# A change to a kernel

A Trainium2 kernel in raw Bass. Each change is traced through the code before it is run; then its result is given, and at the end why.

## The inputs

From the reference program:

~~~python
kernel_name = 'mk_xattn_ffn_d2_seqx_r8_c3dc7c'
~~~

The reference program's inputs, by name, type and shape:

~~~text
x: float32 [8, 128, 512]
ctx_4096: float32 [8, 128, 512]
L0_xattn_Wq: float32 [1536, 512]
L0_xattn_Wk: float32 [384, 512]
L0_xattn_Wv: float32 [384, 512]
L0_xattn_Wo: float32 [512, 1536]
L0_ffn_gate_w: float32 [512, 8]
L0_ffn_up_w: float32 [512, 1024]
L0_ffn_down_w: float32 [1024, 512]
L0_ffn_fc1_w: float32 [512, 256]
L0_ffn_fc2_w: float32 [256, 512]
L0_ffn_expert_w: float32 [256, 256]
L0_ffn_ln_gamma: float32 [512]
L0_ffn_ln_beta: float32 [512]
L1_xattn_Wq: float32 [512, 4096]
L1_xattn_bq: float32 [4096]
L1_xattn_Wkv: float32 [512, 2048]
L1_xattn_bkv: float32 [2048]
L1_xattn_Wo: float32 [4096, 512]
L1_xattn_bo: float32 [512]
L1_ffn_W: float32 [512, 512]
L1_ffn_b: float32 [512]
L1_ffn_A: float32 [512, 32]
L1_ffn_Bmat: float32 [32, 512]
L1_ffn_LiMEs: float32 [8, 32]
~~~

## The kernel

This version passes the check below. Parts that the changes do not touch are left out, as marked.

~~~python
from contextlib import ExitStack
import numpy as np
import concourse.bass as bass
from concourse import mybir
F32 = mybir.dt.float32
F32R = mybir.dt.float32r
ALU = mybir.AluOpType
ACT = mybir.ActivationFunctionType
AX = mybir.AxisListType
RMAX = bass.bass_isa.ReduceOp.max
P = 128
NB = 8
HID = 512
KT = HID // P
TOK = NB * P
HALF = TOK // 2
G = 4
NE = 8
RANK = 32
LN_EPS = 1e-5
class Attention:
    def __init__(self, name, kv_heads, hd, sources, bias, kv0, q0, o0, halves, tail=None):
        self.name, self.kv_heads, self.hd, self.sources, self.bias = name, kv_heads, hd, sources, bias
# ... lines 24 to 28 left out
        self.tiles = 3 if hd == 96 else G
        self.q_uses = self.tiles * 2
        self.kv_uses = sources * 4
        self.proj = self.q_uses + self.kv_uses
        self.evacs = self.proj // 2
        self.v_groups = sources
        self.double = sources == 1
        self.q_steps = [(3, 4), (), (5,)] if sources == 2 else [(4,), (5,), (6, 7)]
        early = min(self.kv_uses, 6)
        self.ahead = [("kv", u) for u in range(early)] + [("q", u) for u in range(self.tiles)]\
            + [("kv", u) for u in range(early, self.kv_uses)]
        n = len(self.ahead)
        self.ahead_steps = [self.ahead[:n // 2], self.ahead[n // 2:n * 3 // 4], self.ahead[n * 3 // 4:]]
        order = []
# ... lines 43 to 55 left out
        self.orders = {False: order, True: own}
        self.bank = {use: order.index(use) % 4 for use in order}
        self.last_bank = {use: own.index(use) % 4 for use in own}
    def score_bank(self, b, last):
        return (self.last_bank if last else self.bank)["s", b]
    def place(self, kind, u):
        return self.ahead.index((kind, u)) if (kind, u) in self.ahead else len(self.ahead) + u - self.tiles
    def by_act(self, kind, u):
        return self.place(kind, u) % 2 == 0
    def projected(self, it, kind, u):
        return it * self.proj + self.place(kind, u) + 1
    def evacuated(self, it, kind, u):
        return it * self.evacs + self.place(kind, u) // 2 + 1
    def wait_bank(self, pe, S, it, kind, n, q_drained=-1, last=False, drained=None):
        order = self.orders[last]
        first = order.index((kind, n))
        for at in range(max(first, 4), first + (self.score_banks if kind == "s" else 1)):
# ... lines 73 to 98 left out
        self.o_hi_done = sem(f"{prefix}_o_hi_done")
        self.o_lo_done = sem(f"{prefix}_o_lo_done")
# ... lines 101 to 138 left out
class Ffn1Sems:
    def __init__(self, sem, prefix):
# ... lines 141 to 144 left out
        self.allmax = sem(f"{prefix}_allmax")
        self.exp = sem(f"{prefix}_exp")
        self.w = sem(f"{prefix}_w")
        self.wT = sem(f"{prefix}_wT")
        self.wT_evac = sem(f"{prefix}_wT_evac")
        self.pmix = sem(f"{prefix}_pmix")
        self.zp = sem(f"{prefix}_zp")
        self.H = sem(f"{prefix}_H")
        self.H_added = sem(f"{prefix}_H_added")
        self.delta = sem(f"{prefix}_delta")
        self.done = sem(f"{prefix}_done")
        self.b_added = sem(f"{prefix}_b_added")
def build_program(nc, A, out):
    L0 = Attention("L0", 4, 96, 2, False, kv0=0, q0=0, o0=0, halves=0,
# ... lines 159 to 165 left out
    EXPERT = L0.kv_heads
    UP = EXPERT + 1
    FC2 = L0.kv_heads
    DOWN = FC2 + 1
    F1_A = L1.kv0 + L1.kv_heads
    F1_W = L1.q0 + L1.kv_heads
    with ExitStack() as ctx:
        def sb(name, shape, dt=F32, stack=ctx):
            return stack.enter_context(nc.sbuf_tensor(name, shape, dt))
        def sem(name):
            return ctx.enter_context(nc.semaphore(name))
# ... lines 177 to 186 left out
        o_hi, o_lo = sb("o_hi", [P, 2048], F32R), sb("o_lo", [P, 2048], F32R)
# ... lines 188 to 217 left out
            beta = sb("beta", [P, HID], stack=st)
        with ExitStack() as st:
            ZH = RANK + NE
            zT = sb("zT", [ZH, TOK], stack=st)
            zp = sb("zp", [RANK, TOK], stack=st)
            wT = sb("wT", [NE, HALF], stack=st)
            b_mat = sb("b_mat", [RANK, HID], stack=st)
            limes = sb("limes", [NE, RANK], stack=st)
            pick = sb("pick", [ZH, 2 * NE], stack=st)
            z_bias = sb("z_bias", [ZH, 1], stack=st)
            b_bc = sb("b_bc", [P, HID], stack=st)
            AC = HALF // P
            hd = sb("hd", [P, 2, AC, NE], stack=st)
            absmax = sb("absmax", [P, 2], stack=st)
            allmax = sb("allmax", [P, 2], stack=st)
            lg = [sb(f"lg{i}", [P, AC, NE], stack=st) for i in range(8)]
            row = [sb(f"row{i}", [P, AC], stack=st) for i in range(6)]
            top8b = sb("top8b", [P, AC, 8], stack=st)
        work = ctx.enter_context(nc.psum_tensor("work", [P, 4, 512], F32))
        pt = ctx.enter_context(nc.psum_tensor("pt", [P, 2, 512], F32))
        ov = ctx.enter_context(nc.psum_tensor("ov", [P, 512], F32))
        yb = ctx.enter_context(nc.psum_tensor("yb", [P, 512], F32))
        y2 = [yb, ov]
        logitsT = relu[:, :, :].rearrange("p a t -> p (a t)")
        d2 = [ov[:, :], pt[:, 1, :]]
        def o_buf(L, part, b):
            if L.double and b % 2:
                return (pT_hi, pT_lo)[part][:, 1, :].rearrange("p (g q) -> p g q", g=G)
            return (oT_hi, oT_lo)[part][:, :, :]
        ov_heads = ov[:, :].rearrange("p (g q) -> p g q", g=G)
# ... lines 248 to 261 left out
        def o_parts(L):
            if L.tiles == G:
                return [((slice(0, L.hd),), (slice(0, L.hd),))]
            third = L.hd // 3
            return [((slice(0, L.hd), slice(0, 3)), (slice(0, L.hd), slice(0, 3)))]\
                + [((slice(L.hd, P), t), (slice(third * t, third * (t + 1)), 3)) for t in range(3)]
        def y_buf(L, b):
            return pt[:, 1, :] if L.double and b % 2 else yb[:, :]
# ... lines 270 to 282 left out
        ffn1_loaded = sem("ffn1_loaded")
# ... lines 284 to 288 left out
        o_loaded, o_hi_done, o_lo_done = sem("o_loaded"), sem("o_hi_done"), sem("o_lo_done")
# ... lines 290 to 294 left out
        S0, S1 = AttentionSems(sem, "L0"), AttentionSems(sem, "L1")
        N = [NormSems(sem, "ln0", 4, ()),
# ... lines 297 to 299 left out
        NA = NormSems(sem, "ln_acc", NB, ())
        f0 = Ffn0Sems(sem, "f0")
        bo_added = sem("bo_added")
        f1 = Ffn1Sems(sem, "f1")
        block = ctx.enter_context(nc.Block())
        @block.sync
        def _(sp):
            def load(raw, src, loaded, lo_done, n):
                sp.wait_ge(lo_done, n)
                sp.dma_start(raw, src).then_inc(loaded, 16)
            def load_q(it):
                tiles = q_raw[:, 0:1536].rearrange("p (k t c) -> p k t c", k=KT, c=P)
                heads = A["l0_q"][it].rearrange("p (k c) -> p k c", k=KT)
                third = heads[:, :, 3 * L0.hd:4 * L0.hd].rearrange("p k (t c) -> p k t c", t=3)
                for k in range(KT):
                    sp.dma_start(tiles[:, k, :, 0:L0.hd], heads[:, k, 0:3 * L0.hd].rearrange("p (t c) -> p t c", t=3))\
                        .then_inc(q_loaded if k == KT - 1 else q_parts_loaded, 16)
                    sp.dma_start(tiles[:, k, :, L0.hd:P], third[:, k, :, :]).then_inc(q_parts_loaded, 16)
            sp.dma_start(kv_raw[:, 0:768], A["l0_kv"][0]).then_inc(kv_loaded, 16)
            for k in range(KT):
                sp.dma_start(qT[:, k, :], A["ctxT"][:, k, :]).then_inc(c_loaded[k], 16)
            sp.dma_start(x[:, 0:4, :], A["x"][0:4].rearrange("b t d -> t b d")).then_inc(x_loaded[0], 16)
            sp.dma_start(ident[:, :], A["ident"]).then_inc(const_loaded, 16)
            sp.dma_start(gate_raw[:, :, :], A["gate"]).then_inc(const_loaded, 16)
            sp.dma_start(x[:, 4:8, :], A["x"][4:8].rearrange("b t d -> t b d")).then_inc(x_loaded[1], 16)
            load_q(0)
            sp.dma_start(o_raw[:, 0:1536], A["l0_o"][0]).then_inc(o_loaded, 16)
            sp.dma_start(bo_bc[:, :], A["bo"]).then_inc(bo_loaded, 16)
            with sp.Fori(1, L0.kv_heads) as it:
                load(kv_raw[:, 0:768], A["l0_kv"][it], kv_loaded, kv_lo_done, it)
                sp.wait_ge(q_lo_done, it)
                load_q(it)
                load(o_raw[:, 0:1536], A["l0_o"][it], o_loaded, o_lo_done, it)
            load(kv_raw[:, 0:1024], A["fc1"], kv_loaded, kv_lo_done, FC1)
            load(q_raw[:, 0:512], A["expert"], q_loaded, q_lo_done, EXPERT)
            load(o_raw[:, 0:1024], A["fc2"], o_loaded, o_lo_done, FC2)
            sp.wait_ge(S0.y_done, L0.kv_heads * NB)
            sp.wait_ge(S0.o_lo_done, L0.kv_heads * NB)
            sp.dma_start(gamma[:, :], A["gamma"]).then_inc(ffn0_loaded, 16)
            sp.dma_start(beta[:, :], A["beta"]).then_inc(ffn0_loaded, 16)
            load(q_raw[:, :], A["up"][0], q_loaded, q_lo_done, UP)
            load(o_raw[:, :], A["down"][0], o_loaded, o_lo_done, DOWN)
            load(q_raw[:, :], A["up"][1], q_loaded, q_lo_done, UP + 1)
            load(kv_raw[:, 0:1030], A["l1_kv"][0], kv_loaded, kv_lo_done, L1.kv0)
            load(o_raw[:, :], A["down"][1], o_loaded, o_lo_done, DOWN + 1)
            load(q_raw[:, :], A["l1_q"][0], q_loaded, q_lo_done, L1.q0)
            load(o_raw[:, :], A["l1_o"][0], o_loaded, o_lo_done, L1.o0)
            with sp.Fori(1, L1.kv_heads) as it:
                load(kv_raw[:, 0:1030], A["l1_kv"][it], kv_loaded, kv_lo_done, it + L1.kv0)
                load(q_raw[:, :], A["l1_q"][it], q_loaded, q_lo_done, it + L1.q0)
                load(o_raw[:, :], A["l1_o"][it], o_loaded, o_lo_done, it + L1.o0)
            load(kv_raw[:, 0:KT * ZH], A["A"], kv_loaded, kv_lo_done, F1_A)
            load(q_raw[:, :], A["W"], q_loaded, q_lo_done, F1_W)
            sp.wait_ge(S1.scores_done, L1.kv_heads * NB)
            for dst, src in ((b_mat, "Bmat"), (limes, "LiMEs"), (pick, "pick"), (b_bc, "b"), (z_bias, "z_bias")):
                sp.dma_start(dst[:, :], A[src]).then_inc(ffn1_loaded, 16)
            for b in range(NB):
                sp.wait_ge(f1.done, b + 1)
                sp.dma_start(out[b], x[:, b, :]).then_inc(out_stored, 16)
            sp.wait_ge(out_stored, 16 * NB)
        @block.tensor
        def _(pe):
            def product(dst, pairs, first=True, last=True):
                n = len(pairs)
                for k, ((l_hi, l_lo), (r_hi, r_lo)) in enumerate(pairs):
                    pe.matmul(dst, l_hi, r_hi, start=first and k == 0, stop=False)
                    pe.matmul(dst, l_hi, r_lo, start=False, stop=False)
                    mm = pe.matmul(dst, l_lo, r_hi, start=False, stop=last and k == n - 1)
                return mm
            def weights(hi, lo, width, at, n):
                return [(hi[:, k * width + at:k * width + at + n], lo[:, k * width + at:k * width + at + n])
                        for k in range(KT)]
            def columns(hi, lo, at, n):
                return [(hi[:, k, at:at + n], lo[:, k, at:at + n]) for k in range(KT)]
            def project(L, S, it, kind, u, bank_free=None):
                if u == 0:
                    if kind == "kv":
                        pe.wait_ge(kv_lo_done, it + (L.kv0 + 1))
                    else:
                        pe.wait_ge(q_lo_done, it + (L.q0 + 1))
                if bank_free:
                    pe.wait_ge(*bank_free)
                else:
                    L.wait_bank(pe, S, it - 1 if (kind, u) in L.ahead else it, kind, u)
                if kind == "kv":
                    half = u // 2 % 2
                    hi, lo = (cT_hi, cT_lo) if u // 4 == 0 else (xT_hi, xT_lo)
                    w = weights(kv_hi, kv_lo, 2 * L.hd, u % 2 * L.hd, L.hd)
                else:
                    half = u // L.tiles
                    hi, lo = xT_hi, xT_lo
                    w = weights(q_hi, q_lo, L.tiles * P, u % L.tiles * P, P)
                rows = L.hd if kind == "kv" else P
                product(work[0:rows, L.bank[kind, u], :], list(zip(w, columns(hi, lo, half * HALF, HALF))))\
                    .then_inc(S.proj_done, 1)
            def transpose_v(L, S, it, g):
                if g:
                    pe.wait_ge(S.v_lo_done, it * L.v_groups + g)
                else:
                    pe.wait_ge(S.dve_evac, L.evacuated(it, "kv", 3))
                    if L.double:
                        pe.wait_ge(S.max_done, it * NB + 1)
                for j in range(8):
                    mm = pe.transpose(pt[:, j // 4, j % 4 * P:j % 4 * P + L.hd],
                                      vT[0:L.hd, (8 * g + j) * P:(8 * g + j + 1) * P], ident[0:L.hd, 0:L.hd])
                mm.then_inc(S.vt_done, 1)
            def scores(L, S, it, b, norm=None):
                if b == 0:
                    pe.wait_ge(S.act_evac, it * L.evacs + (len(L.ahead) + 1) // 2)
                    pe.wait_ge(S.dve_evac, it * L.evacs + len(L.ahead) // 2)
                if b == 4:
                    pe.wait_ge(S.act_evac, L.evacuated(it, "q", L.q_uses - 2))
                    pe.wait_ge(S.dve_evac, L.evacuated(it, "q", L.q_uses - 1))
                L.wait_bank(pe, S, it, "s", b, L.q_uses - 1 if b == 4 else -1, norm is not None, norm and {"x": norm.lo})
                bank = L.score_bank(b, norm is not None)
                dst = work[:, bank:bank + L.score_banks, :].rearrange("p a (g k) -> p (a g) k", k=L.keys)
                for g in range(G):
                    mm = pe.matmul(dst[:, g, :], qT[0:L.hd, g, b * P:(b + 1) * P],
                                   kT[0:L.hd, b * L.keys:(b + 1) * L.keys], start=True, stop=True)
                mm.then_inc(S.scores_done, 1)
            def transpose_p(L, S, it, b):
                pe.wait_ge(S.norm_done, it * NB + (b + 1))
                if b == 0:
                    pe.wait_ge(S.v_lo_done, (it + 1) * L.v_groups)
                for c in range(L.sources):
                    for g in range(G):
                        mm = pe.transpose(pt[:, c, g * P:(g + 1) * P],
                                          prob[:, b % 2, g * L.keys + c * P:g * L.keys + (c + 1) * P],
                                          ident[:, :])
                    mm.then_inc(S.pt_done, 1)
            def values(L, S, it, b):
                if b:
                    pe.wait_ge(S.o_lo_done, it * NB + b)
                for c in range(L.sources):
                    pe.wait_ge(S.pt_lo_done, (it * NB + b) * L.sources + (c + 1))
                    at = (c * NB + b) * L.hd
                    mm = product(ov[0:L.hd, :], [((v_hi[:, at:at + L.hd], v_lo[:, at:at + L.hd]),
                                                  (pT_hi[:, c, :], pT_lo[:, c, :]))], c == 0, c == L.sources - 1)
                mm.then_inc(S.pv_done, 1)
            def output(L, S, it, b, tiles=None):
                tiles = tiles or range(L.tiles)
                if tiles[0] == 0:
                    if b == 0:
                        pe.wait_ge(o_lo_done, it + (L.o0 + 1))
                    before = 2 if L.double else 1
                    if b >= before:
                        pe.wait_ge(S.y_added, it * NB + (b + 1 - before))
                    pe.wait_ge(S.o_lo_done, it * NB + (b + 1))
                mm = product(y_buf(L, b), [((o_buf(L, 0, b)[:, g, :], o_buf(L, 1, b)[:, g, :]),
                                            (o_hi[:, g * HID:(g + 1) * HID], o_lo[:, g * HID:(g + 1) * HID]))
                                           for g in tiles], tiles[0] == 0, tiles[-1] == L.tiles - 1)
                if tiles[-1] == L.tiles - 1:
                    mm.then_inc(S.y_done, 1)
            def attention_head(L, S, it, norm=None):
                if L.v_groups == 2:
                    transpose_v(L, S, it, 0)
                for i in range(NB + 3):
                    if i < 2:
                        scores(L, S, it, i)
                        for u in L.q_steps[i]:
                            project(L, S, it, "q", u)
                            if u == 4:
                                transpose_v(L, S, it, L.v_groups - 1)
                    elif i == 2:
                        transpose_p(L, S, it, 0)
                        project(L, S, it, "q", L.q_steps[2][0])
                        values(L, S, it, 0)
                        for u in L.q_steps[2][1:]:
# ... lines 468 to 517 left out
            def early_x(L, S, norm, b):
                L.wait_bank(pe, S, L.kv_heads - 1, "x", b, last=True, drained={**drained_by, "x": norm.lo})
                transpose_x(norm, b, ())
# ... lines 521 to 528 left out
            def big_h(b):
                if b == 0:
                    pe.wait_ge(q_lo_done, F1_W + 1)
                pe.wait_ge(N[3].lo, b + 1)
                L1.wait_bank(pe, S1, L1.kv_heads - 1, "h", b, last=True, drained=drained_by)
                product(work[:, L1.last_bank["h", b], :],
                        [((xT_hi[:, k, b * P:(b + 1) * P], xT_lo[:, k, b * P:(b + 1) * P]),
                          (q_hi[:, k * HID:(k + 1) * HID], q_lo[:, k * HID:(k + 1) * HID]))
                         for k in range(KT)]).then_inc(f1.H, 1)
            def attention(L, S, norm):
                with pe.Fori(0, L.kv_heads - 1) as it:
                    attention_head(L, S, it)
                attention_head(L, S, L.kv_heads - 1, norm)
# ... lines 542 to 551 left out
            def drained(n):
                pe.wait_ge(n.lo, NB)
# ... lines 554 to 568 left out
            def evac_of(L, S, kind, u):
                return (S.act_evac if L.by_act(kind, u) else S.dve_evac), L.evacuated(0, kind, u)
# ... lines 571 to 653 left out
            def z_half(half):
                if half == 0:
                    pe.wait_ge(kv_lo_done, F1_A + 1)
                pe.wait_ge(N[3].lo, 4 * half + 4)
                L1.wait_bank(pe, S1, L1.kv_heads - 1, "z", half, last=True, drained=drained_by)
                product(work[0:ZH, L1.last_bank["z", half], :],
                        list(zip(weights(kv_hi, kv_lo, ZH, 0, ZH), columns(xT_hi, xT_lo, half * HALF, HALF))))\
                    .then_inc(f1.z, 1)
            z_half(0)
            early_x(L1, S1, N[3], 6)
            big_h(2)
            early_x(L1, S1, N[3], 7)
            big_h(3)
            z_half(1)
            big_h(4)
            pe.wait_ge(ffn1_loaded, 80)
            pe.wait_ge(f1.z_evac, 2)
            pe.wait_ge(S1.y_added, L1.kv_heads * NB)
            small = pt[:, 0, 0:2 * AC * NE].rearrange("p (a c e) -> p a c e", a=2, c=AC)
            for c in range(AC):
                mm = pe.matmul(small[:, :, c, :], zT[:, 2 * P * c + 1:2 * P * (c + 1):2], pick[:, :],
                               start=True, stop=True)
            mm.then_inc(f1.small, 1)
            for b in range(5, NB):
                big_h(b)
            pe.wait_ge(f1.w, 1)
            for c in range(AC):
                mm = pe.transpose(pt[0:NE, 1, c * P:(c + 1) * P], lg[5][:, c, :], ident[:, :])
            mm.then_inc(f1.wT, 1)
            pe.wait_ge(f1.wT_evac, 1)
            pe.matmul(yb[0:RANK, :], limes[:, :], wT[:, :], start=True, stop=True).then_inc(f1.pmix, 1)
            for b in range(NB):
                pe.wait_ge(f1.zp, 1 if b < 4 else 2)
                if b >= 2:
                    pe.wait_ge(f1.done, b - 1)
                pe.matmul(d2[b % 2], zp[:, b * P:(b + 1) * P], b_mat[:, :], start=True, stop=True)\
                    .then_inc(f1.delta, 1)
        @block.scalar
        def _(act):
            def split_hi(hi, raw, start, end, rows, loaded, in_use, at, value):
                act.wait_ge(loaded, at * 16 + 16)
                if in_use is not None:
                    act.wait_ge(in_use, value)
                return act.activation(hi[0:rows, start:end], raw[0:rows, start:end], ACT.Copy)
            def copy_bias(at):
                act.wait_ge(kv_loaded, at * 16 + 16)
                act.activation(bias_now[:, 0:G], kv_raw[:, 1024:1024 + G], ACT.Copy, scale=L1.scale)
                act.activation(bias_now[:, G:G + 2], kv_raw[:, 1024 + G:1030], ACT.Copy).then_inc(bias_copied, 2)
            def evac_part(L, dst, src, col, scale):
                if L.bias:
                    return act.activation(dst, src, ACT.Identity, bias=bias_now[:, col:col + 1], scale=scale)
                return act.activation(dst, src, ACT.Copy, scale=scale)
            def evacuate(L, S, it, *uses):
                for kind, u in uses:
                    if L.by_act(kind, u):
                        act.wait_ge(S.proj_done, L.projected(it, kind, u))
                        bank = L.bank[kind, u]
                        if kind == "kv":
                            dst, col = kv_place(L, u)
                            evac_part(L, dst, work[0:L.hd, bank, :], G + col, 1.0).then_inc(S.act_evac, 1)
                        else:
                            t = u % L.tiles
                            for dst, rows in q_parts(L, t, u // L.tiles):
                                done = evac_part(L, qT[dst], work[rows, bank, :], t, L.scale)
                            done.then_inc(S.act_evac, 1)
            def evac_v(L, S, it, g):
                act.wait_ge(S.vt_done, it * L.v_groups + (g + 1))
                act.activation(v_hi[:, 8 * g * L.hd:8 * (g + 1) * L.hd].rearrange("p (j d) -> p j d", d=L.hd),
                               pt[:, :, :].rearrange("p a (j d) -> p (a j) d", d=P)[:, :, 0:L.hd], ACT.Copy)\
                    .then_inc(S.v_hi_done, 1)
            def pT_upper(L, S, it, b):
                for c in range(L.sources):
                    act.wait_ge(S.pt_done, (it * NB + b) * L.sources + (c + 1))
                    act.activation(pT_hi[:, c, :], pt[:, c, :], ACT.Copy).then_inc(S.pt_hi_done, 1)
            def oT_upper(L, S, it, b):
                act.wait_ge(S.pv_done, it * NB + (b + 1))
                for dst, src in o_parts(L):
                    copy = act.activation(o_buf(L, 0, b)[dst], ov_heads[src], ACT.Copy)
                copy.then_inc(S.o_hi_done, 1)
            def lin_hi(w):
                half, which, m = w // 4, w // 2 % 2, w % 2
                act.wait_ge(f0.lin, w + 1)
                act.activation(h_hi[:, 2 * which + m, half * HALF:(half + 1) * HALF], work[:, 2 * half + m, :], ACT.Copy)\
                    .then_inc(f0.lin_hi, 1)
            def head(L, S, it, norm, next_kv, next_q):
                if L.v_groups == 2:
                    evac_v(L, S, it, 0)
                for i in range(NB + 3):
                    if not L.double and i >= 4:
                        oT_upper(L, S, it, i - 3)
                    if norm is not None and not L.double and i == 6:
                        norm_hi(norm, 0)
                        norm_hi(norm, 1)
                    if i >= NB and norm is None:
                        evacuate(L, S, it + 1, *L.ahead_steps[i - NB])
                    b = i - 2
                    if i == (2 if L.double else 1) or 4 <= i < NB + 2:
                        pT_upper(L, S, it, max(b, 0))
                    if (i if L.double else i - 1) in (3, 4, 5):
                        next_weights(L, S, it, i if L.double else i - 1, norm, next_kv, next_q)
                    if i == 2:
                        evacuate(L, S, it, *[("q", u) for u in L.q_steps[2][:1]])
                    if i == 2 or L.double and 3 <= i < NB:
                        oT_upper(L, S, it, b)
                    if i == 2:
                        pT_upper(L, S, it, 1)
                    if i < NB:
                        act.wait_ge(S.max_done, it * NB + (i + 1))
                        bank = L.score_bank(i, norm is not None)
                        s = work[:, bank:bank + L.score_banks, :].rearrange("p a (g k) -> p (a g) k", k=L.keys)
                        for g in range(G):
                            e = act.activation(prob[:, i % 2, g * L.keys:(g + 1) * L.keys], s[:, g, :], ACT.Exp,
                                               bias=neg_max[:, i % 2, g:g + 1],
                                               accum_out=exp_sum[:, i % 2, g:g + 1])
                            if (g + 1) % (G // L.score_banks) == 0:
                                e.then_inc(S.exp_done, 1)
                    if i < 2:
                        evacuate(L, S, it, *[("q", u) for u in L.q_steps[i]])
                    if i == 0:
                        evac_v(L, S, it, L.v_groups - 1)
                        split_hi(o_hi, o_raw, 0, L.tiles * HID, P, o_loaded, S.scores_done, it + L.o0, it * NB + 1)\
                            .then_inc(o_hi_done, 1)
                    if norm is not None and 4 <= i < NB:
                        normalise_x(norm, i - 4, x[:, i - 4, :])
                    if norm is not None and L.double:
                        if i >= NB:
                            normalise_x(norm, i - 4, x[:, i - 4, :])
                        if i >= 5:
                            norm_hi(norm, i - 5)
                    elif norm is not None and i == NB:
                        norm_hi(norm, 2)
                        norm_hi(norm, 3)
                    if norm is not None and not L.double and i >= NB:
                        normalise_x(norm, i - 4, x[:, i - 4, :])
                        if i > NB:
                            norm_hi(norm, i - 5)
                            lin_hi(i - NB - 1)
                    if L.double and i in (NB, NB + 1):
                        oT_upper(L, S, it, b)
# ... lines 793 to 807 left out
            def attention(L, S, norm, next_kv, next_q, own_kv, own_q):
                with act.Fori(0, L.kv_heads - 1) as it:
                    head(L, S, it, None, own_kv, own_q)
                head(L, S, L.kv_heads - 1, norm, next_kv, next_q)
            def normalise_x(n, b, src, dst=None):
                act.wait_ge(n.shift, b + 1)
                if dst is None:
                    if b >= n.bufs:
                        act.wait_ge(n.t, b - n.bufs + 1)
                    dst = xn_buf(n, b)
                act.activation(dst, src, ACT.Identity, bias=minus_mean[:, b:b + 1], scale=rstd[:, b:b + 1])\
                    .then_inc(n.xn, 1)
            def norm_hi(n, b):
                act.wait_ge(n.t, b + 1)
                act.activation(xT_hi[:, :, b * P:(b + 1) * P], x_bank(n, b).rearrange("p (k t) -> p k t", k=KT),
                               ACT.Copy).then_inc(n.hi, 1)
# ... lines 824 to 890 left out
            norm_hi(N[2], 6)
            norm_hi(N[2], 7)
            attention(L1, S1, N[3], KT * ZH, 2048, 1024, 2048)
            normalise_x(N[3], NB - 1, x[:, NB - 1, :])
            norm_hi(N[3], 6)
            norm_hi(N[3], 7)
            act.wait_ge(f1.dve, 10)
            act.activation(lg[2][:, :, :], lg[1][:, :, :], ACT.Exp).then_inc(f1.exp, 1)
            act.wait_ge(f1.dve, 13 + AC + 1)
            act.activation(lg[4][:, :, :], lg[3][:, :, :], ACT.Exp, scale=-2.0).then_inc(f1.exp, 1)
        @block.gpsimd
        def _(pool):
            def split_lo(lo, raw, hi, n, rows, hi_done, done, at):
                pool.wait_ge(hi_done, at + 1)
                pool.tensor_tensor(lo[0:rows, 0:n], raw[0:rows, 0:n], hi[0:rows, 0:n].bitcast(F32), ALU.subtract)\
                    .then_inc(done, 1)
            def split_lo_part(lo, raw, hi, start, end, hi_done, at):
# ... lines 908 to 910 left out
            def normalise(L, S, it, b):
                pool.wait_ge(S.rcp_done, it * NB + (b + 1))
                p = prob[:, b % 2, 0:G * L.keys].rearrange("p (g k) -> p g k", g=G)
                pool.tensor_tensor(p, p, exp_rcp[:, b % 2, :].unsqueeze(2).broadcast_to([P, G, L.keys]), ALU.mult)\
                    .then_inc(S.norm_done, 1)
            def add_b(b):
                pool.wait_ge(ffn1_loaded, 80)
                pool.wait_ge(N[3].xn, b + 1)
                pool.tensor_tensor(x[:, b, :], x[:, b, :], b_bc[:, :], ALU.add).then_inc(f1.b_added, 1)
            def head(L, S, it, next_kv, next_q, norm=None):
                for b in range(NB):
                    if norm is not None and b >= 4:
                        rstd_of(norm, b - 4)
                    normalise(L, S, it, b)
                    if b == 0:
                        split_lo(o_lo, o_raw, o_hi, L.tiles * HID, P, o_hi_done, o_lo_done, it + L.o0)
                    if b == 3:
                        split_lo(kv_lo, kv_raw, kv_hi, next_kv, P, kv_hi_done, kv_lo_done, it + (L.kv0 + 1))
                    if b == 4:
                        split_lo_part(q_lo, q_raw, q_hi, 0, next_q // 2, q_half_done, it + L.halves)\
                            .then_inc(q_lo_half, 1)
                    if b == 5:
                        split_lo_part(q_lo, q_raw, q_hi, next_q // 2, next_q, q_hi_done, it + (L.q0 + 1))\
                            .then_inc(q_lo_done, 1)
                if norm is not None:
                    for b in range(4, NB):
                        rstd_of(norm, b)
                        if L.double:
                            add_b(b - 4)
            def attention(L, S, norm, next_kv, next_q, own_kv, own_q):
                with pool.Fori(0, L.kv_heads - 1) as it:
                    head(L, S, it, own_kv, own_q)
                head(L, S, L.kv_heads - 1, next_kv, next_q, norm)
# ... lines 944 to 995 left out
                    pool.tensor_tensor(x[:, b, :], x[:, b, :], bo_bc[:, :], ALU.add).then_inc(bo_added, 1)
            attention(L1, S1, N[3], KT * ZH, 2048, 1024, 2048)
            for b in range(4, NB):
                add_b(b)
            pool.wait_ge(f1.dve, 1)
            pool.partition_all_reduce(allmax[:, :], absmax[:, :], P, RMAX).then_inc(f1.allmax, 1)
        @block.vector
        def _(dve):
            def evac_part(L, dst, src, col, scale):
                if L.bias:
                    return dve.tensor_scalar(dst, src, scale, bias_now[:, col:col + 1], ALU.mult, ALU.add)
                return dve.tensor_scalar(dst, src, scale, None, ALU.mult)
            def evacuate(L, S, it, *uses):
                for kind, u in uses:
                    if not L.by_act(kind, u):
                        dve.wait_ge(S.proj_done, L.projected(it, kind, u))
                        bank = L.bank[kind, u]
                        if kind == "kv":
                            dst, col = kv_place(L, u)
                            evac_part(L, dst, work[0:L.hd, bank, :], G + col, 1.0).then_inc(S.dve_evac, 1)
                        else:
                            t = u % L.tiles
                            for dst, rows in q_parts(L, t, u // L.tiles):
                                done = evac_part(L, qT[dst], work[rows, bank, :], t, L.scale)
                            done.then_inc(S.dve_evac, 1)
            def evac_v(L, S, it, g):
                dve.wait_ge(S.v_hi_done, it * L.v_groups + (g + 1))
                at = slice(8 * g * L.hd, 8 * (g + 1) * L.hd)
                dve.tensor_tensor(v_lo[:, at].rearrange("p (j d) -> p j d", d=L.hd),
                                  pt[:, :, :].rearrange("p a (j d) -> p (a j) d", d=P)[:, :, 0:L.hd],
                                  v_hi[:, at].bitcast(F32).rearrange("p (j d) -> p j d", d=L.hd),
                                  ALU.subtract).then_inc(S.v_lo_done, 1)
            def add_y(L, S, it, b):
                dve.wait_ge(S.y_done, it * NB + (b + 1))
                dve.tensor_tensor(x[:, b, :], x[:, b, :], y_buf(L, b), ALU.add).then_inc(S.y_added, 1)
            def head(L, S, it, norm=None):
                if L.v_groups == 2:
                    evac_v(L, S, it, 0)
                for i in range(NB + 3):
                    b = i - 2
                    if not L.double and i >= 4:
                        oT_lower(L, S, it, i - 3)
                    if norm is not None and not L.double and i == 6:
                        norm_lo(norm, 0)
                        norm_lo(norm, 1)
                    if i >= NB and norm is None:
                        evacuate(L, S, it + 1, *L.ahead_steps[i - NB])
                    if L.double and (i == 2 or 4 <= i < NB + 2):
                        pT_lower(L, S, it, b)
                    if i == 2:
                        oT_lower(L, S, it, 0)
                        evacuate(L, S, it, *[("q", u) for u in L.q_steps[2]])
                    if i < NB:
                        negative_max(L, S, it, i, norm is not None)
                    if i == 2:
                        pT_lower(L, S, it, 1)
                    if not L.double and (i == 1 or 4 <= i < NB + 2):
                        pT_lower(L, S, it, max(b, 0))
                    if norm is not None and i >= 4:
                        shift(norm, i - 4)
                    if L.double and 3 <= i < NB + 2:
                        oT_lower(L, S, it, b)
                    if i >= 3:
                        add_share(L, S, it, i - 3, norm)
                    if i < NB:
                        dve.wait_ge(S.exp_done, it * (NB * L.score_banks) + (i + 1) * L.score_banks)
                        dve.reciprocal(exp_rcp[:, i % 2, :], exp_sum[:, i % 2, :]).then_inc(S.rcp_done, 1)
                    if i == 0:
                        evac_v(L, S, it, L.v_groups - 1)
                    if i < 2:
                        evacuate(L, S, it, *[("q", u) for u in L.q_steps[i]])
                    if norm is not None and L.double and i >= 5:
                        norm_lo(norm, i - 5)
                        if i > NB:
                            add_h(i - NB - 1)
                    elif norm is not None and not L.double and i == NB:
                        norm_lo(norm, 2)
                        norm_lo(norm, 3)
                    elif norm is not None and i > NB:
                        norm_lo(norm, i - 5)
                        lin_lo(i - NB - 1)
                if norm is not None:
                    shift(norm, NB - 1)
            def negative_max(L, S, it, b, last):
                dve.wait_ge(S.scores_done, it * NB + (b + 1))
                bank = L.score_bank(b, last)
                s = work[:, bank:bank + L.score_banks, :].rearrange("p a (g k) -> p (a g) k", k=L.keys)
                dve.tensor_reduce(neg_max[:, b % 2, :], s, AX.X, ALU.max, negate=True).then_inc(S.max_done, 1)
# ... lines 1084 to 1096 left out
            def pT_lower(L, S, it, b):
                for c in range(L.sources):
                    dve.wait_ge(S.pt_hi_done, (it * NB + b) * L.sources + (c + 1))
                    dve.tensor_tensor(pT_lo[:, c, :], pt[:, c, :], pT_hi[:, c, :].bitcast(F32), ALU.subtract)\
                        .then_inc(S.pt_lo_done, 1)
            def oT_lower(L, S, it, b):
                dve.wait_ge(S.o_hi_done, it * NB + (b + 1))
                for dst, src in o_parts(L):
                    lower = dve.tensor_tensor(o_buf(L, 1, b)[dst], ov_heads[src],
                                              o_buf(L, 0, b)[dst].bitcast(F32), ALU.subtract)
                lower.then_inc(S.o_lo_done, 1)
            def attention(L, S, norm):
                with dve.Fori(0, L.kv_heads - 1) as it:
                    head(L, S, it)
                head(L, S, L.kv_heads - 1, norm)
            def statistics(n, src, b):
                dve.bn_stats(stats[:, b, :], src[:, b, :]).then_inc(n.stat, 1)
                dve.wait_ge(n.stat, 2 * b + 1)
                dve.bn_aggr(mean_var[:, b, :], stats[:, b, :]).then_inc(n.stat, 1)
# ... lines 1116 to 1126 left out
            def norm_lo(n, b):
                dve.wait_ge(n.hi, b + 1)
                dve.tensor_tensor(xT_lo[:, :, b * P:(b + 1) * P], x_bank(n, b).rearrange("p (k t) -> p k t", k=KT),
                                  xT_hi[:, :, b * P:(b + 1) * P].bitcast(F32), ALU.subtract).then_inc(n.lo, 1)
# ... lines 1131 to 1196 left out
            def statistics_x(b):
                dve.wait_ge(f0.x_done, b + 1)
                statistics(N[2], x, b)
# ... lines 1200 to 1224 left out
            norm_lo(N[2], 6)
            norm_lo(N[2], 7)
            evacuate(L1, S1, 0, ("q", 3))
            attention(L1, S1, N[3])
            def evac_z(half):
                dve.wait_ge(f1.z, half + 1)
                dve.wait_ge(ffn1_loaded, 80)
                dve.tensor_scalar(zT[:, half * HALF:(half + 1) * HALF], work[0:ZH, L1.last_bank["z", half], :],
                                  z_bias[:, :], None, ALU.add).then_inc(f1.z_evac, 1)
            evac_z(0)
            norm_lo(N[3], 6)
            add_h(2)
            norm_lo(N[3], 7)
# ... lines 1238 to 1241 left out
            both = pt[:, 0, 0:2 * AC * NE].rearrange("p (a e) -> p a e", a=2)
            dve.tensor_reduce(absmax[:, :], both, AX.X, ALU.max, apply_absolute_value=True).then_inc(f1.dve, 1)
            dve.tensor_copy(hd[:, :, :, :].rearrange("p a c e -> p (a c e)"), pt[:, 0, 0:2 * AC * NE]).then_inc(f1.dve, 1)
            step = [2]
# ... lines 1246 to 1249 left out
            def per_row(r):
                return r[:, :].unsqueeze(2).broadcast_to([P, AC, NE])
# ... lines 1252 to 1285 left out
            for half in range(2):
                pairs = slice(half * HALF // 2, (half + 1) * HALF // 2)
                of_pairs = lambda t: t[0:RANK, :].rearrange("p (a two) -> p a two", two=2)[:, pairs, :]
                dve.scalar_tensor_tensor(out=of_pairs(zp), in0=of_pairs(zT), scalar=0.5,
                                         in1=yb[0:RANK, pairs].unsqueeze(2).broadcast_to([RANK, HALF // 2, 2]),
                                         op0=ALU.mult, op1=ALU.mult).then_inc(f1.zp, 1)
            for b in range(NB):
                dve.wait_ge(f1.delta, b + 1)
                dve.wait_ge(f1.H_added, b + 1)
                dve.tensor_tensor(x[:, b, :], x[:, b, :], d2[b % 2], ALU.add).then_inc(f1.done, 1)
def laid_out(i):
    def tiles(w):
        return w.reshape(-1, P, w.shape[-1]).transpose(1, 0, 2).reshape(P, -1)
    def rows(v):
        return np.broadcast_to(v, (P, v.shape[0]))
    wq, wk, wv, wo = (i[f"L0_xattn_W{n}"] for n in "qkvo")
# ... lines 1302 to 1337 left out
def kernel(**inputs):
# ... lines 1339 to 1342 left out
    aps = {n: nc.dram_tensor(f"in_{n}", v.shape, mybir.dt.from_np(v.dtype), kind="ExternalInput").ap()
           for n, v in arrays.items()}
    out = nc.dram_tensor("out_0", (NB, P, HID), F32, kind="ExternalOutput").ap()
# ... lines 1346 to 1349 left out
~~~

## The check

Each version is built for the chip and then run in the instruction-level simulator with its race detector on. The run must end, and the outputs must be finite and agree with the reference within bounds. A version can fail by a data race, a semaphore race, a deadlock, NaN or inf, wrong values, a read of memory that it has not written, or a refusal by the build. The simulator fills memory that was never written with NaN and refuses most reads of bytes that still belong to an earlier tile.

## Change 1, to the kernel above

~~~diff
--- before.py
+++ after.py
@@ -33,6 +33,7 @@
         self.evacs = self.proj // 2
         self.v_groups = sources
         self.double = sources == 1
+        self.o_count = 1 if self.tiles == G else 4
         self.q_steps = [(3, 4), (), (5,)] if sources == 2 else [(4,), (5,), (6, 7)]
         early = min(self.kv_uses, 6)
         self.ahead = [("kv", u) for u in range(early)] + [("q", u) for u in range(self.tiles)]\
@@ -149,6 +150,11 @@
         self.wT_evac = sem(f"{prefix}_wT_evac")
         self.pmix = sem(f"{prefix}_pmix")
         self.zp = sem(f"{prefix}_zp")
+        self.zp_hi = sem(f"{prefix}_zp_hi")
+        self.zp_again = sem(f"{prefix}_zp_again")
+        self.zp_lo = sem(f"{prefix}_zp_lo")
+        self.b_hi = sem(f"{prefix}_b_hi")
+        self.b_lo = sem(f"{prefix}_b_lo")
         self.H = sem(f"{prefix}_H")
         self.H_added = sem(f"{prefix}_H_added")
         self.delta = sem(f"{prefix}_delta")
@@ -221,7 +227,7 @@
             zT = sb("zT", [ZH, TOK], stack=st)
             zp = sb("zp", [RANK, TOK], stack=st)
             wT = sb("wT", [NE, HALF], stack=st)
-            b_mat = sb("b_mat", [RANK, HID], stack=st)
+            b_raw = sb("b_raw", [3 * RANK, HID], stack=st)
             limes = sb("limes", [NE, RANK], stack=st)
             pick = sb("pick", [ZH, 2 * NE], stack=st)
             z_bias = sb("z_bias", [ZH, 1], stack=st)
@@ -233,6 +239,9 @@
             lg = [sb(f"lg{i}", [P, AC, NE], stack=st) for i in range(8)]
             row = [sb(f"row{i}", [P, AC], stack=st) for i in range(6)]
             top8b = sb("top8b", [P, AC, 8], stack=st)
+            HI, LO, AGAIN = slice(0, RANK), slice(RANK, 2 * RANK), slice(2 * RANK, 3 * RANK)
+            b3 = sb("b3", [3 * RANK, HID], F32R, st)
+            zp3 = sb("zp3", [3 * RANK, TOK], F32R, st)
         work = ctx.enter_context(nc.psum_tensor("work", [P, 4, 512], F32))
         pt = ctx.enter_context(nc.psum_tensor("pt", [P, 2, 512], F32))
         ov = ctx.enter_context(nc.psum_tensor("ov", [P, 512], F32))
@@ -334,7 +343,7 @@
             load(q_raw[:, 0:512], A["expert"], q_loaded, q_lo_done, EXPERT)
             load(o_raw[:, 0:1024], A["fc2"], o_loaded, o_lo_done, FC2)
             sp.wait_ge(S0.y_done, L0.kv_heads * NB)
-            sp.wait_ge(S0.o_lo_done, L0.kv_heads * NB)
+            sp.wait_ge(S0.o_lo_done, L0.kv_heads * NB * L0.o_count)
             sp.dma_start(gamma[:, :], A["gamma"]).then_inc(ffn0_loaded, 16)
             sp.dma_start(beta[:, :], A["beta"]).then_inc(ffn0_loaded, 16)
             load(q_raw[:, :], A["up"][0], q_loaded, q_lo_done, UP)
@@ -351,8 +360,10 @@
             load(kv_raw[:, 0:KT * ZH], A["A"], kv_loaded, kv_lo_done, F1_A)
             load(q_raw[:, :], A["W"], q_loaded, q_lo_done, F1_W)
             sp.wait_ge(S1.scores_done, L1.kv_heads * NB)
-            for dst, src in ((b_mat, "Bmat"), (limes, "LiMEs"), (pick, "pick"), (b_bc, "b"), (z_bias, "z_bias")):
+            for dst, src in ((limes, "LiMEs"), (pick, "pick"), (b_bc, "b"), (z_bias, "z_bias")):
                 sp.dma_start(dst[:, :], A[src]).then_inc(ffn1_loaded, 16)
+            for rows in (HI, LO, AGAIN):
+                sp.dma_start(b_raw[rows, :], A["Bmat"]).then_inc(ffn1_loaded, 16)
             for b in range(NB):
                 sp.wait_ge(f1.done, b + 1)
                 sp.dma_start(out[b], x[:, b, :]).then_inc(out_stored, 16)
@@ -429,7 +440,7 @@
                     mm.then_inc(S.pt_done, 1)
             def values(L, S, it, b):
                 if b:
-                    pe.wait_ge(S.o_lo_done, it * NB + b)
+                    pe.wait_ge(S.o_lo_done, (it * NB + b) * L.o_count)
                 for c in range(L.sources):
                     pe.wait_ge(S.pt_lo_done, (it * NB + b) * L.sources + (c + 1))
                     at = (c * NB + b) * L.hd
@@ -444,10 +455,11 @@
                     before = 2 if L.double else 1
                     if b >= before:
                         pe.wait_ge(S.y_added, it * NB + (b + 1 - before))
-                    pe.wait_ge(S.o_lo_done, it * NB + (b + 1))
-                mm = product(y_buf(L, b), [((o_buf(L, 0, b)[:, g, :], o_buf(L, 1, b)[:, g, :]),
-                                            (o_hi[:, g * HID:(g + 1) * HID], o_lo[:, g * HID:(g + 1) * HID]))
-                                           for g in tiles], tiles[0] == 0, tiles[-1] == L.tiles - 1)
+                for g in tiles:
+                    pe.wait_ge(S.o_lo_done, (it * NB + b) * L.o_count + (min(g + 1, L.o_count - 1) + 1))
+                    mm = product(y_buf(L, b), [((o_buf(L, 0, b)[:, g, :], o_buf(L, 1, b)[:, g, :]),
+                                                (o_hi[:, g * HID:(g + 1) * HID], o_lo[:, g * HID:(g + 1) * HID]))],
+                                 g == 0, g == L.tiles - 1)
                 if tiles[-1] == L.tiles - 1:
                     mm.then_inc(S.y_done, 1)
             def attention_head(L, S, it, norm=None):
@@ -458,7 +470,7 @@
                         scores(L, S, it, i)
                         for u in L.q_steps[i]:
                             project(L, S, it, "q", u)
-                            if u == 4:
+                            if u == L.q_steps[0][0]:
                                 transpose_v(L, S, it, L.v_groups - 1)
                     elif i == 2:
                         transpose_p(L, S, it, 0)
@@ -666,7 +678,7 @@
             big_h(3)
             z_half(1)
             big_h(4)
-            pe.wait_ge(ffn1_loaded, 80)
+            pe.wait_ge(ffn1_loaded, 7 * 16)
             pe.wait_ge(f1.z_evac, 2)
             pe.wait_ge(S1.y_added, L1.kv_heads * NB)
             small = pt[:, 0, 0:2 * AC * NE].rearrange("p (a c e) -> p a c e", a=2, c=AC)
@@ -682,11 +694,13 @@
             mm.then_inc(f1.wT, 1)
             pe.wait_ge(f1.wT_evac, 1)
             pe.matmul(yb[0:RANK, :], limes[:, :], wT[:, :], start=True, stop=True).then_inc(f1.pmix, 1)
+            pe.wait_ge(f1.b_lo, 1)
             for b in range(NB):
-                pe.wait_ge(f1.zp, 1 if b < 4 else 2)
+                pe.wait_ge(f1.zp_again, 1 if b < 4 else 2)
+                pe.wait_ge(f1.zp_lo, 1 if b < 4 else 2)
                 if b >= 2:
                     pe.wait_ge(f1.done, b - 1)
-                pe.matmul(d2[b % 2], zp[:, b * P:(b + 1) * P], b_mat[:, :], start=True, stop=True)\
+                pe.matmul(d2[b % 2], zp3[:, b * P:(b + 1) * P], b3[:, :], start=True, stop=True)\
                     .then_inc(f1.delta, 1)
         @block.scalar
         def _(act):
@@ -728,8 +742,7 @@
             def oT_upper(L, S, it, b):
                 act.wait_ge(S.pv_done, it * NB + (b + 1))
                 for dst, src in o_parts(L):
-                    copy = act.activation(o_buf(L, 0, b)[dst], ov_heads[src], ACT.Copy)
-                copy.then_inc(S.o_hi_done, 1)
+                    act.activation(o_buf(L, 0, b)[dst], ov_heads[src], ACT.Copy).then_inc(S.o_hi_done, 1)
             def lin_hi(w):
                 half, which, m = w // 4, w // 2 % 2, w % 2
                 act.wait_ge(f0.lin, w + 1)
@@ -768,9 +781,10 @@
                             if (g + 1) % (G // L.score_banks) == 0:
                                 e.then_inc(S.exp_done, 1)
                     if i < 2:
-                        evacuate(L, S, it, *[("q", u) for u in L.q_steps[i]])
+                        evacuate(L, S, it, *[("q", u) for u in L.q_steps[i][:1]])
                     if i == 0:
                         evac_v(L, S, it, L.v_groups - 1)
+                        evacuate(L, S, it, *[("q", u) for u in L.q_steps[0][1:]])
                         split_hi(o_hi, o_raw, 0, L.tiles * HID, P, o_loaded, S.scores_done, it + L.o0, it * NB + 1)\
                             .then_inc(o_hi_done, 1)
                     if norm is not None and 4 <= i < NB:
@@ -894,10 +908,17 @@
             normalise_x(N[3], NB - 1, x[:, NB - 1, :])
             norm_hi(N[3], 6)
             norm_hi(N[3], 7)
+            act.wait_ge(ffn1_loaded, 7 * 16)
+            act.activation(b3[:, :], b_raw[:, :], ACT.Copy).then_inc(f1.b_hi, 1)
             act.wait_ge(f1.dve, 10)
             act.activation(lg[2][:, :, :], lg[1][:, :, :], ACT.Exp).then_inc(f1.exp, 1)
             act.wait_ge(f1.dve, 13 + AC + 1)
             act.activation(lg[4][:, :, :], lg[3][:, :, :], ACT.Exp, scale=-2.0).then_inc(f1.exp, 1)
+            for half in range(2):
+                act.wait_ge(f1.zp, half + 1)
+                at = slice(half * HALF, (half + 1) * HALF)
+                act.activation(zp3[HI, at], zp[:, at], ACT.Copy).then_inc(f1.zp_hi, 1)
+                act.activation(zp3[AGAIN, at], zp[:, at], ACT.Copy).then_inc(f1.zp_again, 1)
         @block.gpsimd
         def _(pool):
             def split_lo(lo, raw, hi, n, rows, hi_done, done, at):
@@ -914,7 +935,7 @@
                 pool.tensor_tensor(p, p, exp_rcp[:, b % 2, :].unsqueeze(2).broadcast_to([P, G, L.keys]), ALU.mult)\
                     .then_inc(S.norm_done, 1)
             def add_b(b):
-                pool.wait_ge(ffn1_loaded, 80)
+                pool.wait_ge(ffn1_loaded, 7 * 16)
                 pool.wait_ge(N[3].xn, b + 1)
                 pool.tensor_tensor(x[:, b, :], x[:, b, :], b_bc[:, :], ALU.add).then_inc(f1.b_added, 1)
             def head(L, S, it, next_kv, next_q, norm=None):
@@ -999,6 +1020,10 @@
                 add_b(b)
             pool.wait_ge(f1.dve, 1)
             pool.partition_all_reduce(allmax[:, :], absmax[:, :], P, RMAX).then_inc(f1.allmax, 1)
+            pool.wait_ge(f1.allmax, 1)
+            pool.wait_ge(f1.b_hi, 1)
+            pool.tensor_tensor(b3[AGAIN, :], b_raw[AGAIN, :], b3[AGAIN, :].bitcast(F32), ALU.subtract)\
+                .then_inc(f1.b_lo, 1)
         @block.vector
         def _(dve):
             def evac_part(L, dst, src, col, scale):
@@ -1043,8 +1068,11 @@
                     if L.double and (i == 2 or 4 <= i < NB + 2):
                         pT_lower(L, S, it, b)
                     if i == 2:
+                        if not L.double:
+                            evacuate(L, S, it, *[("q", u) for u in L.q_steps[2]])
                         oT_lower(L, S, it, 0)
-                        evacuate(L, S, it, *[("q", u) for u in L.q_steps[2]])
+                        if L.double:
+                            evacuate(L, S, it, *[("q", u) for u in L.q_steps[2]])
                     if i < NB:
                         negative_max(L, S, it, i, norm is not None)
                     if i == 2:
@@ -1060,10 +1088,11 @@
                     if i < NB:
                         dve.wait_ge(S.exp_done, it * (NB * L.score_banks) + (i + 1) * L.score_banks)
                         dve.reciprocal(exp_rcp[:, i % 2, :], exp_sum[:, i % 2, :]).then_inc(S.rcp_done, 1)
+                    if i < 2:
+                        evacuate(L, S, it, *[("q", u) for u in L.q_steps[i][:1]])
                     if i == 0:
                         evac_v(L, S, it, L.v_groups - 1)
-                    if i < 2:
-                        evacuate(L, S, it, *[("q", u) for u in L.q_steps[i]])
+                        evacuate(L, S, it, *[("q", u) for u in L.q_steps[0][1:]])
                     if norm is not None and L.double and i >= 5:
                         norm_lo(norm, i - 5)
                         if i > NB:
@@ -1100,11 +1129,10 @@
                     dve.tensor_tensor(pT_lo[:, c, :], pt[:, c, :], pT_hi[:, c, :].bitcast(F32), ALU.subtract)\
                         .then_inc(S.pt_lo_done, 1)
             def oT_lower(L, S, it, b):
-                dve.wait_ge(S.o_hi_done, it * NB + (b + 1))
-                for dst, src in o_parts(L):
-                    lower = dve.tensor_tensor(o_buf(L, 1, b)[dst], ov_heads[src],
-                                              o_buf(L, 0, b)[dst].bitcast(F32), ALU.subtract)
-                lower.then_inc(S.o_lo_done, 1)
+                for part, (dst, src) in enumerate(o_parts(L)):
+                    dve.wait_ge(S.o_hi_done, (it * NB + b) * L.o_count + (part + 1))
+                    dve.tensor_tensor(o_buf(L, 1, b)[dst], ov_heads[src], o_buf(L, 0, b)[dst].bitcast(F32),
+                                      ALU.subtract).then_inc(S.o_lo_done, 1)
             def attention(L, S, norm):
                 with dve.Fori(0, L.kv_heads - 1) as it:
                     head(L, S, it)
@@ -1228,7 +1256,7 @@
             attention(L1, S1, N[3])
             def evac_z(half):
                 dve.wait_ge(f1.z, half + 1)
-                dve.wait_ge(ffn1_loaded, 80)
+                dve.wait_ge(ffn1_loaded, 7 * 16)
                 dve.tensor_scalar(zT[:, half * HALF:(half + 1) * HALF], work[0:ZH, L1.last_bank["z", half], :],
                                   z_bias[:, :], None, ALU.add).then_inc(f1.z_evac, 1)
             evac_z(0)
@@ -1289,6 +1317,11 @@
                 dve.scalar_tensor_tensor(out=of_pairs(zp), in0=of_pairs(zT), scalar=0.5,
                                          in1=yb[0:RANK, pairs].unsqueeze(2).broadcast_to([RANK, HALF // 2, 2]),
                                          op0=ALU.mult, op1=ALU.mult).then_inc(f1.zp, 1)
+            for half in range(2):
+                dve.wait_ge(f1.zp_hi, half + 1)
+                at = slice(half * HALF, (half + 1) * HALF)
+                dve.tensor_tensor(zp3[LO, at], zp[:, at], zp3[HI, at].bitcast(F32), ALU.subtract)\
+                    .then_inc(f1.zp_lo, 1)
             for b in range(NB):
                 dve.wait_ge(f1.delta, b + 1)
                 dve.wait_ge(f1.H_added, b + 1)
~~~

### Trace

1. The hunks in order.
 - `o_count` is 1 for four tiles, else 4.
 - `Ffn1Sems` gains `zp_hi`, `zp_again`, `zp_lo`, `b_hi`, `b_lo`.
 - `b_mat` [32,512] becomes `b_raw` [96,512]; `b3` [96,512] and `zp3` [96,1024] F32R are added.
 - SP: the `S0.o_lo_done` wait is scaled; four loads plus three of `Bmat` raise `ffn1_loaded`.
 - PE: `values` and `output` counts; the place of `transpose_v`; `ffn1_loaded` 112; delta matmuls on `zp3`, `b3`.
 - ACT: an increment per part in `oT_upper`; q evacuation order; `b3` and `zp3` copies.
 - Pool: `ffn1_loaded` 112; the `b3[AGAIN]` subtract.
 - DVE: evacuation order at i = 0 and i = 2; a wait and increment per part in `oT_lower`; 112; `zp3[LO]`.

2. Counts of `o_count`. L0 has hd 96, so tiles = 3 and `o_parts` returns 1 + 3 = 4 parts; L1 has tiles = 4 and one part. For L0 at it = 0, b = 0 the parts raise `S.o_hi_done` and `S.o_lo_done` to 1..4; at b = 1 to 5..8; at it = 3, b = 7 to 125..128. SP waits 4*8*4 = 128, which agrees. `values` at b = 1 waits 4, the whole of b = 0. Only ACT raises the first and only DVE the second, each a strict FIFO engine, so no foreign increment meets a printed wait.

3. `output` with partial counts. The wait is `min(g + 1, L.o_count - 1) + 1`: g = 0 gives 2, g = 1 gives 3, g = 2 gives 4. Tile 0 needs part 0 (rows 0:96, tiles 0:3) and part 1 (rows 96:128, tile 0): two parts. Tile 2 needs part 0 and part 3, the fourth in order, so the count 4. L1 gives 1 for every g. Parts still being written while tile 0 is read have other tile columns in rows 96:128, so these SBUF bytes are disjoint. `start` is set only at g == 0 and `stop` only at the last tile, so the group in `yb` still accumulates. This closes.

4. Are ACT and DVE still kept apart on bank `ov`? Before, one increment followed the last copy, and `oT_lower` waited for it. Now each copy carries `.then_inc(S.o_hi_done, 1)`, and DVE waits `(it * NB + b) * L.o_count + (part + 1)`. At it = 0, b = 0: ACT copies part 0, source `ov_heads[0:96, 0:3]`, and the semaphore becomes 1. DVE is released and subtracts from that same source, while ACT goes on to part 1, source `ov_heads[0:32, 3]`. No wait stands between the ACT copies. Nothing orders the DVE read of part 0 against the ACT reads of parts 1, 2 and 3.

5. Do these reads meet in one bank and quadrant? `ov` is [P,512] F32, 2 KiB per partition, one bank. Group 3 is columns 384:512, groups 0:3 are columns 0:384, so the bytes differ. The partitions meet: DVE part 0 covers quadrants 0, 1 and 2; ACT part 1 is quadrant 0, part 2 quadrant 1, part 3 quadrant 2. The Trainium skill's page "PSUM — Partial Sum Buffer" states that two engines on one bank and quadrant at once raise a collision, a ScalarE read against a VectorE read included, and disjoint columns do not help. DVE part 1 against ACT part 2 is in different quadrants and would be harmless; part 0 against the later parts is not. It recurs for every block of every L0 head. Ordinary byte hazards are absent, since both sides only read `ov`; the suspicion stands as a bank conflict.

6. L1 at the same place: one part, so DVE waits for ACT's only copy. `values` of the next block waits `o_lo_done`, so PE does not write `ov` during either read. The conflict is confined to L0.

7. The moved `transpose_v`. L0: PE now runs scores 0, q3, v group 1, q4. Place of q3 is 11 (DVE), q4 is 12 (ACT), q5 is 13 (DVE). DVE evacuates q3, then group 1; ACT does group 1, then q4. Both follow PE's order, so no cycle appears there. `scores` at b = 0 has waited for all eleven early evacuations, so `vT` for group 1 is there. For L1, `q_steps[0][0]` is 4 as before, and q4 has place 8 (ACT). `wait_bank` is partly left out, so its exact bank waits are not traced.

8. The DVE swap at i = 2 for L0. PE issues `transpose_p(0)`, q5, `values(0)`. DVE now evacuates q5 before `oT_lower(0)`, which needs `values(0)`. The evacuation waits only for q5's projection, issued earlier. No cycle.

9. `ffn1_loaded`: limes, pick, b_bc, z_bias and three `Bmat` copies are seven loads, 112. Every printed wait is 112, the full total, so no partial DMA count is trusted.

10. `b3`. ACT waits 112, copies 96 rows and raises `b_hi`; Pool waits for it and overwrites rows 64:96 with raw minus rounded, then raises `b_lo`; PE waits `b_lo`. Both Pool inputs and the output are SBUF rows 64:96. The rows hold hi, hi, lo.

11. `zp3`. DVE raises `zp` per half of 512 columns; ACT writes rows 0:32 and 64:96; DVE writes rows 32:64 after `zp_hi`. PE waits `zp_again` and `zp_lo`, and `zp_lo` implies `zp_hi`. At b = 3 columns 384:512 need count 1; at b = 4 columns 512:640 need 2. The rows hold hi, lo, hi, so the 96-row contraction is hi·hi + lo·hi + hi·lo, the intended three terms. DVE's two SBUF inputs both start at partition 0, avoiding the different-quadrant case. DVE finishes both halves before its `f1.delta` wait, and ACT needs only `zp` counts already raised, so no loop of waits.

12. The new tensors share stack memory with buffers whose declarations are left out. `b_raw` keeps the old 2 KiB width, so later offsets do not shift; `b3` and `zp3` come last, 6 KiB per partition, and are written only late by ACT, Pool and DVE. What lies under them cannot be traced, and the total cannot be formed.

13. Weighing. The arithmetic, counts and new operands close. The one finding is the earlier release of DVE onto bank `ov` while ACT still reads the same quadrants, unordered in every L0 block from the first. It is met long before the new FFN code. The forecast is a reported PSUM bank conflict; the doubt is whether the check treats two reads as a conflict as the chip does.

Verdict before the run: it fails with a data race (chance of passing: 42 in 100).

### Result

The version failed with a data race.

~~~text
PsumBankConflict: PSUM bank conflict (core 0): DVE READ(ov) and the earlier Activation READ(ov) both use PSUM bank 6, partitions 0-31, and nothing orders them: the earlier instruction is Activation instruction #48 and engine DVE is only synchronized with Activation instructions through #47.
Prior Instruction I-3396 : ACT Activation out=[dt.float32r@oT_hi_set+49152:[[512, 32], [1, 128]]] in=[dt.float32@ov_set+384:[[512, 32], [1, 128]], 0, 1, 0] func=ActivationFunctionType.Copy  update:S[L0_o_hi_done]++1
Current Instruction I-4778 : DVE TensorTensor wait:S[L0_o_hi_done]>=R[DVE_tmp_4775] out=[dt.float32r@oT_lo_set:[[512, 96], [1, 384]]] in=[dt.float32@ov_set:[[512, 96], [1, 384]], dt.float32@oT_hi_set:[[512, 96], [1, 384]]] op=AluOpType.subtract  update:S[L0_o_lo_done]++1
~~~

## Trying a fix

Steps 4 and 5 found this: Activation #48, I-3396, is the part 1 read at `ov_set+384`, partitions 0-31; DVE's I-4778 is part 0, synchronized only through #47. DVE must await every ACT part; its per-part increments can stay for `output`.

~~~diff
--- before.py
+++ after.py
@@ -1130,6 +1130,6 @@
                         .then_inc(S.pt_lo_done, 1)
             def oT_lower(L, S, it, b):
-                for part, (dst, src) in enumerate(o_parts(L)):
-                    dve.wait_ge(S.o_hi_done, (it * NB + b) * L.o_count + (part + 1))
+                dve.wait_ge(S.o_hi_done, (it * NB + b + 1) * L.o_count)
+                for dst, src in o_parts(L):
                     dve.tensor_tensor(o_buf(L, 1, b)[dst], ov_heads[src], o_buf(L, 0, b)[dst].bitcast(F32),
                                       ALU.subtract).then_inc(S.o_lo_done, 1)
~~~

The count becomes 4, 8, up to 128 in L0, so all four ACT reads precede DVE's first; L1's count is unchanged. ACT waits for no DVE part between its copies, so no cycle arises. DVE still raises `o_lo_done` per part for PE. The remaining risk is a second fault in the untested late code, such as `b3` and `zp3` over left-out buffers, or a left-out wait with an old count. Chance of passing: 82 in 100.

The patched version passed the check.

The run shows that the conflict on `ov` is gone and that the check reports no second fault; the patched version was not run on a chip. The patch cures the fault, and with the parts in the printed order it adds no more order than needed: DVE's part 0 covers quadrants 0 to 2 and must await every ACT part, and parts 1 to 3 come after it in DVE's FIFO. To run part 1 beside ACT's part 2, or part 2 beside part 3, in other quadrants, DVE would have to take part 0 after the part that is to overlap. The increments of `o_lo_done` per part stay.

## Why change 1 failed

The rule is in both the message and the Trainium skill's PSUM page: two engines on one bank and quadrant at once collide, reads against reads included, even at disjoint columns. The page measured wrong data from such overlapping reads, so on a chip these reads could return wrong data when they overlap. Before the change, `copy.then_inc(S.o_hi_done, 1)` followed the last copy only, so no DVE read of the block could start before it.

The trace in hindsight. The forecast was right. Steps 4 and 5 decided it, and both hold. The result settles the doubt in step 13 whether two reads count as a conflict: they do. Steps 7 and 12 left bank waits and the stack layout untraced because the lines are left out. The patched version keeps those edits and passed the check, so no second fault was reported there, though no run tested any of them alone.

To carry over. When a completion increment is moved from the last of several PSUM copies to each copy, check every newly released access by another engine against the copies still to come, by bank and 32-partition quadrant and not by bytes alone, even when both engines only read.
